# PSUM bank rotation of the natural-order score tiles (the row-maximum pass), with its waits on PE and the matching DVE reads

A Trainium2 kernel in raw Bass, reviewed for correctness before it was run.

## The reference

~~~python
import numpy as np
import jax
import jax.numpy as jnp
def _softmax(x, axis=-1):
    return jax.nn.softmax(x, axis=axis)
def _gelu(x):
    return jax.nn.gelu(x, approximate=True)
def _silu(x):
    return jax.nn.silu(x)
def _sigmoid(x):
    return jax.nn.sigmoid(x)
def _layernorm(x, axis=-1, eps=1e-05):
    m = jnp.mean(x, axis=axis, keepdims=True)
    v = jnp.var(x, axis=axis, keepdims=True)
    return (x - m) / jnp.sqrt(v + eps)
def _scatter_add(tgt, idx, src, axis=0):
    return tgt.at[idx].add(src)
def _segment_sum(src, seg, n):
    return jax.ops.segment_sum(src, seg, n)
kernel_name = 'mk_xattn_seq_d1_seqx_r4_954da3'
def setup_inputs(seed: int=0):
    np.random.seed(seed)
    _w = jnp.asarray
    def _rec_inputs():
        import jax
        import jax.numpy as jnp
        _rk = jax.random.key(seed)
        x = -0.0003929 + 0.9999 * jax.random.normal(jax.random.fold_in(_rk, 1), (16, 112, 1024), jnp.float32)
        _lenS = 112 - jax.random.randint(jax.random.fold_in(_rk, 7), (16,), 0, max(1, 112 // 4) + 1, jnp.int32)
        _lenS2 = 375 - jax.random.randint(jax.random.fold_in(_rk, 8), (16,), 0, max(1, 375 // 4) + 1, jnp.int32)
        _ctx_4096P = jax.random.normal(jax.random.fold_in(_rk, 11), (16, 16, 1024), jnp.float32)
        _ctx_4096c = jax.random.dirichlet(jax.random.fold_in(_rk, 511), 0.3 * jnp.ones((16,), jnp.float32), (16, 375))
        _ctx_4096t = jnp.einsum('bsk,bkd->bsd', _ctx_4096c, _ctx_4096P)
        _ctx_4096t = _ctx_4096t * jax.lax.rsqrt(jnp.mean(jnp.square(_ctx_4096t)) + 1e-12) * 0.953939
        ctx_4096 = 2.81802e-05 + 1.00001 * (_ctx_4096t + 0.3 * jax.random.normal(jax.random.fold_in(_rk, 611), (16, 375, 1024), jnp.float32))
        return (x, ctx_4096)
    x, ctx_4096 = _rec_inputs()
    def _L0_xattn_setup():
        import jax, jax.numpy as jnp
        import numpy as np
        H = 1024
        NH = 32
        NKV = 8
        HD = H // NH
        R = 16
        SCALING = 32.0 / 16.0
        def _lora_linear(x, W, A, B):
            return x @ W + SCALING * (x @ A @ B)
        key = jax.random.key(seed)
        ks = jax.random.split(key, 16)
        d = {'hidden_states': jax.random.normal(ks[0], (4, 256, H), jnp.float32), 'traces': jax.random.normal(ks[1], (4, 256, H), jnp.float32), 'Wq': jax.random.normal(ks[2], (H, H), jnp.float32) * 0.02, 'Aq': jax.random.normal(ks[3], (H, R), jnp.float32) * 0.02, 'Bq': jax.random.normal(ks[4], (R, H), jnp.float32) * 0.02, 'Wk': jax.random.normal(ks[5], (H, NKV * HD), jnp.float32) * 0.02, 'Ak': jax.random.normal(ks[6], (H, R), jnp.float32) * 0.02, 'Bk': jax.random.normal(ks[7], (R, NKV * HD), jnp.float32) * 0.02, 'Wv': jax.random.normal(ks[8], (H, NKV * HD), jnp.float32) * 0.02, 'Av': jax.random.normal(ks[9], (H, R), jnp.float32) * 0.02, 'Bv': jax.random.normal(ks[10], (R, NKV * HD), jnp.float32) * 0.02, 'Wo': jax.random.normal(ks[11], (H, H), jnp.float32) * 0.02, 'Ao': jax.random.normal(ks[12], (H, R), jnp.float32) * 0.02, 'Bo': jax.random.normal(ks[13], (R, H), jnp.float32) * 0.02}
        return d
    _L0_xattn_all = _L0_xattn_setup()
    _L0_xattn_in = {k: v for k, v in _L0_xattn_all.items() if k in ('Wq', 'Aq', 'Bq', 'Wk', 'Ak', 'Bk', 'Wv', 'Av', 'Bv', 'Wo', 'Ao', 'Bo')}
    del _L0_xattn_all
    return {'x': x, 'ctx_4096': ctx_4096, 'L0_xattn_Wq': _L0_xattn_in['Wq'], 'L0_xattn_Aq': _L0_xattn_in['Aq'], 'L0_xattn_Bq': _L0_xattn_in['Bq'], 'L0_xattn_Wk': _L0_xattn_in['Wk'], 'L0_xattn_Ak': _L0_xattn_in['Ak'], 'L0_xattn_Bk': _L0_xattn_in['Bk'], 'L0_xattn_Wv': _L0_xattn_in['Wv'], 'L0_xattn_Av': _L0_xattn_in['Av'], 'L0_xattn_Bv': _L0_xattn_in['Bv'], 'L0_xattn_Wo': _L0_xattn_in['Wo'], 'L0_xattn_Ao': _L0_xattn_in['Ao'], 'L0_xattn_Bo': _L0_xattn_in['Bo']}
def reference(x, ctx_4096, L0_xattn_Wq, L0_xattn_Aq, L0_xattn_Bq, L0_xattn_Wk, L0_xattn_Ak, L0_xattn_Bk, L0_xattn_Wv, L0_xattn_Av, L0_xattn_Bv, L0_xattn_Wo, L0_xattn_Ao, L0_xattn_Bo):
    import jax
    import jax.numpy as jnp
    def _L0_xattn_ref(hidden_states, traces, Wq, Aq, Bq, Wk, Ak, Bk, Wv, Av, Bv, Wo, Ao, Bo):
        import jax, jax.numpy as jnp
        import numpy as np
        H = 1024
        NH = 32
        NKV = 8
        HD = H // NH
        R = 16
        SCALING = 32.0 / 16.0
        def _lora_linear(x, W, A, B):
            return x @ W + SCALING * (x @ A @ B)
        bsz, q_len, _ = hidden_states.shape
        t_len = traces.shape[1]
        groups = NH // NKV
        q = _lora_linear(hidden_states, Wq, Aq, Bq).reshape(bsz, q_len, NH, HD)
        q = jnp.transpose(q, (0, 2, 1, 3))
        k = _lora_linear(traces, Wk, Ak, Bk).reshape(bsz, t_len, NKV, HD)
        v = _lora_linear(traces, Wv, Av, Bv).reshape(bsz, t_len, NKV, HD)
        k = jnp.transpose(k, (0, 2, 1, 3))
        v = jnp.transpose(v, (0, 2, 1, 3))
        k = jnp.repeat(k, groups, axis=1)
        v = jnp.repeat(v, groups, axis=1)
        scores = jnp.einsum('bhqd,bhtd->bhqt', q, k) / jnp.sqrt(jnp.asarray(HD, q.dtype))
        attn = jax.nn.softmax(scores, axis=-1)
        context = jnp.einsum('bhqt,bhtd->bhqd', attn, v)
        context = jnp.transpose(context, (0, 2, 1, 3)).reshape(bsz, q_len, H)
        out = _lora_linear(context, Wo, Ao, Bo)
        return hidden_states + out
    x = _L0_xattn_ref(x, ctx_4096, L0_xattn_Wq, L0_xattn_Aq, L0_xattn_Bq, L0_xattn_Wk, L0_xattn_Ak, L0_xattn_Bk, L0_xattn_Wv, L0_xattn_Av, L0_xattn_Bv, L0_xattn_Wo, L0_xattn_Ao, L0_xattn_Bo)
    return x
_drawn_inputs = setup_inputs
def setup_inputs(seed=0):
    import zlib
    import numpy as np
    out = dict(_drawn_inputs(seed))
    spreads = {}
    factors = {'L0_xattn_Aq': 8.0, 'L0_xattn_Bq': 8.0, 'L0_xattn_Ak': 8.0, 'L0_xattn_Bk': 8.0}
    for name, (base, spread) in spreads.items():
        noise = np.random.default_rng([zlib.crc32(name.encode()), seed]).standard_normal(out[name].shape)
        drawn = base * np.exp(spread * noise) if base else spread * noise
        out[name] = jnp.asarray(drawn.astype(out[name].dtype))
    for name, factor in factors.items():
        out[name] = (out[name] * factor).astype(out[name].dtype)
    return out
~~~

## The kernel before

This version passed the check below.

Parts that the change does not touch are left out, as marked.

~~~python
from contextlib import ExitStack
import concourse.bass as bass
from concourse import mybir
ALU = mybir.AluOpType
ACT = mybir.ActivationFunctionType
AX = mybir.AxisListType
F32 = mybir.dt.float32
F32R = mybir.dt.float32r
B, NQ, H = 16, 112, 1024
NT = 375
NH, NKV, HD = 32, 8, 32
R = 16
LORA = 32.0 / 16.0
P = 128
KC = H // P
HALVES = 2
JH = NKV // HALVES
RH = NH // NKV
QH = RH * NQ
KVW = NKV * HD
TC = 3
TR = NT // TC
NTE = NT + 1
QG = 4
GROUPS = B // QG
QS = 4
CTX_ROWS = (slice(0, 112), slice(112, 125))
SM = 1.0 / float(HD) ** 0.5
ROWS = B * NQ
OT = ROWS // P
BANK = 512
WBLK = H
assert TR * TC == NT and QH <= BANK and OT * P == ROWS and GROUPS * QG == B
STK = 3 * HD
NS = TC * JH
SUMS = 2 * JH
NN = JH * RH
STM = STK + 1
NAT = 0
STB = 2
TURN = 3
VA, VB = 4, 5
CTX = 6
DEN = 7
S_IN_DEN = (1, 3, 5, 7, 9, 11)
FOLD = 2
FOLD_O = 4
DENSE = 4
OUT = (6, 4)
PLAN = sorted(
# ... lines 51 to 54 left out
    + [(f"{kind}0", j, 0.53 + 0.045 * j) for kind in "EF" for j in range(JH)]
    + [(f"{kind}1", j, 0.82) for kind in "EF" for j in range(JH)],
    key=lambda item: item[2])
COST = {"S": QH, "P": 16 * QH, "N": NTE, "M": 2 * NQ, "V": 3 * KVW, "T": 2 * NT, "K": 2.7 * NTE,
        "W": 2 * BANK, "O": 6 * BANK, "Z": 3 * BANK}
LAG = 3
OLAG = 4
def half_order(h, has):
    dense = []
    if h == 0:
        for k in range(KC):
            dense += [("V", t, k) for t in range(TC) if "V" in has]
            dense += [("T", k - LAG, 0)] if "T" in has and k >= LAG else []
    if h == 1:
        for k in range(KC):
            dense += [("K", 0, k)] if "K" in has else []
            dense += [("T", KC - LAG + k // 2, 0)] if "T" in has and k % 2 == 0 and k // 2 < LAG else []
        dense += [("K", 1, k) for k in range(KC) if "K" in has]
    for name, first in (("W0", 0), ("W1", 4), ("W2", 8)):
        if name in has:
            for n in range(first, first + 4 if name != "W2" else KC + OLAG):
                dense += [("W", n, 0)] if n < KC else []
                dense += [("O", n - OLAG, 0)] if OLAG <= n < KC + OLAG else []
    if "W2" in has:
        dense += [("Z", m, k) for m in range(2) for k in range(KC)]
    need = {"S": "A", "P": "A", "D": "D", "A": "D", "I": "G", "J": "G", "N": "N", "M": "N",
            "E0": "K", "F0": "K", "E1": "K", "F1": "K"}
    plan = [item for item in PLAN if need[item[0]] in has]
    order, at = [], 0
    total = sum(COST.get(piece[0], 0) for piece in dense + plan)
    for piece in dense:
        while plan and plan[0][2] * total <= at:
            order.append((plan[0][0], plan[0][1], 0))
            at += COST.get(plan.pop(0)[0], 0)
        order.append(piece)
        at += COST[piece[0]]
        if piece[0] == "K" and piece[2] == KC - 1:
            early = [item for item in order if item[0] in (f"E{piece[1]}", f"F{piece[1]}")]
            order = [item for item in order if item not in early] + early
    order += [(kind, i, 0) for kind, i, _ in plan]
    for half in range(HALVES if "K" in has else 0):
        assert order.index(("K", half, KC - 1)) < order.index((f"E{half}", 0, 0))
    return order + [("E", 0, 0)]
def score_bank(i):
    return DEN if i in S_IN_DEN else STB
def at_least(eng, sem, n):
    if not isinstance(n, int) or n > 0:
        eng.wait_ge(sem, n)
def xattn_kernel(nc, x, ctxt, Wq, Aq, Bq, Wk, Ak, Bk, Wv, Av, Bv, Wo, Ao, Bo, out):
    stack = ExitStack()
    with stack:
        base = (nc.sbuf_base + 31) // 32 * 32
        limit = nc.sbuf_usable_end
        top = [base]
        def region(size):
            at = top[0]
            top[0] += (size + 31) // 32 * 32
            assert top[0] <= limit, (top[0], limit)
            return at
        def place(name, shape, dt, at):
            n = 4
            for s in shape[1:]:
                n *= s
            return nc.alloc_sbuf_tensor_at(name, shape, dt, offset=at), at + (n + 31) // 32 * 32
        r_small = region(512 + 128 + 128 + 2 * NQ * 4 + 512)
        r_ab = region(2 * 4 * H)
        r_w = region(2 * KC * H * 4)
        r_kv = region(4 * KC * KVW * 4)
        r_ct = region(2 * KC * QG * NQ * 4)
        r_cin = region(TC * H * 4)
        r_ks = region(2 * NKV * NTE * 4)
        r_v = region(2 * TC * KVW * 4)
        r_x = region(QG * H * 4 + 2 * QG * QH * 4)
        at = r_small
        ident, at = place("ident", [P, P], F32, at)
        ones, at = place("ones", [TR, HD], F32, at)
        maxima, at = place("maxima", [NQ, HALVES, JH * RH], F32, at)
        neg_max, at = place("neg_max", [JH * RH, HALVES, NQ], F32R, at)
        a_in, at = place("a_in", [P, KC, R], F32, at)
        a_dup, at = place("a_dup", [P, KC, 4, 32], F32, r_ab)
        b_in, at = place("b_in", [P, H], F32, at)
        wq_hi, at = place("wq_hi", [P, KC, H], F32R, r_w)
        wq_lo, at = place("wq_lo", [P, KC, H], F32R, at)
        at = r_w
        qst = [None, None]
        for par in range(2):
            qst[par], at = place(f"q_stack{par}", [P, NKV, QH], F32R, at)
        probs, at = place("probs", [TR, TC, JH, QH], F32, at)
        prob_sum, at = place("prob_sum", [TR, JH, QH], F32, at)
        den_sb, at = place("denominators", [P, QH], F32, at)
        den_rows, at = place("den_rows", [NH, NQ], F32, at)
# ... lines 146 to 155 left out
        xt_lo, at = place("xt_lo", [P, KC, QG * NQ], F32R, at)
        ct_hi, at = place("ct_hi", [P, KC, NTE], F32R, r_ct)
        ct_lo, at = place("ct_lo", [P, KC, NTE], F32R, r_ct + KC * QG * NQ * 4)
        ctx_in, at = place("ctx_in", [TR, TC, H], F32, r_cin)
        wo_hi, at = place("wo_hi", [P, KC, H], F32R, r_kv)
# ... lines 161 to 164 left out
        for par in range(2):
            kst[par], at = place(f"k_stack{par}", [P, NKV, NTE], F32R, at)
        at = r_v
        for par in range(2):
# ... lines 169 to 172 left out
        def staging(tag, at):
# ... lines 174 to 179 left out
            b_st, at = place(f"b_stack{tag}", [P, H], F32R, at)
            return raw, wsum, a_st, b_st, at
        raw1, wsum1, ast1, bst1, at = staging("_qkv", r_ks)
        assert at <= r_x
# ... lines 184 to 197 left out
        res[1], at = place("residual1", [P, H], F32, at)
        res[0], at = place("residual0", [P, H], F32, r_ks + NKV * NTE * 4)
        ps = stack.enter_context(nc.psum_tensor("ps", [P, 8, BANK], F32))
        q_scr = nc.dram_tensor("q_scratch", [2, B, HALVES, P, QH], F32, kind="Internal").ap()
        at_scr = nc.dram_tensor("attn_scratch", [P, KC, ROWS], F32, kind="Internal").ap()
        den_scr = nc.dram_tensor("den_scratch", [NH, ROWS], F32, kind="Internal").ap()
        inv_scr = nc.dram_tensor("inv_scratch", [NH, ROWS], F32, kind="Internal").ap()
        def sem(name):
            return stack.enter_context(nc.semaphore(name))
# ... lines 207 to 239 left out
        v_done = sem("v_done")
        v_set = sem("v_set")
        q_in = [[sem(f"q_in{h}{par}") for par in range(2)] for h in range(HALVES)]
        nat_done = sem("nat_done")
        max_done = sem("max_done")
        m_turned = sem("m_turned")
        m_neg = sem("m_neg")
# ... lines 247 to 271 left out
        def ct_bank(b, k):
            return NAT + k % 2 if isinstance(b, int) and b == 0 else TURN
        def q_bank(g, c):
            first = isinstance(g, int) and g == 0 and c in (2, 3)
            return CTX + c % 2 if first else DENSE + c % 2
        def natural(w):
            return w.rearrange("(k p) n -> k p n", p=P)
        W_ALL = [
            (Wq, Aq, Bq, H), (Wk, Ak, Bk, KVW), (Wv, Av, Bv, KVW), (Wo, Ao, Bo, H),
        ]
        W_O = 3
        FIRST_BLOCK = [0, KC, KC + 2, KC + 4, 2 * KC + 4]
        QKV_BLOCKS = FIRST_BLOCK[W_O]
        A_LOADS = [16, 32, 48, 48 + 16 * NKV]
        B_LOADS = [16 * 4 * (w + 1) for w in range(4)]
        RAW_LOADS = []
# ... lines 288 to 290 left out
        def lo_by_pool(g):
            return int(g % 2 == 1 and not KC <= g < QKV_BLOCKS)
        def lo_count(g):
            return sum(lo_by_pool(n) == lo_by_pool(g) for n in range(g + 1))
        def wait_lo(eng, g):
            eng.wait_ge(w_lo[lo_by_pool(g)], lo_count(g))
# ... lines 297 to 299 left out
        def w_block(w, n):
            if w == 0:
                return wq_hi[:, n, :], wq_lo[:, n, :]
            if w == W_O:
                return wo_hi[:, n, :], wo_lo[:, n, :]
            hi, lo = (wk_hi, wk_lo) if w == 1 else (wv_hi, wv_lo)
            return (t[:, 4 * n:4 * n + 4, :].rearrange("p k n -> p (k n)") for t in (hi, lo))
        def run_steps(eng, step, second_queries, wo_factors):
            full = ({"A", "D", "V", "T", "N", "Q"}, {"A", "D", "G", "T", "K", "C", "N", "Q"})
# ... lines 309 to 334 left out
        def _(sp):
# ... lines 336 to 353 left out
            def load_raw(w, n):
                W = W_ALL[w][0]
# ... lines 356 to 460 left out
            def step(pair, off, has):
                b = 2 * pair + off
                for h in range(HALVES):
# ... lines 464 to 469 left out
                    for kind, i, k in half_order(h, has[h]):
                        if kind == "A":
                            store_attn(b - 1 + h, 1 - h)
                        elif kind == "D":
                            if "G" in has[h]:
                                at_least(sp, den_stored, 16 * 2 * b)
                            store_den(sp, 2 * b + h - 1, b - 1 + h, 1 - h)
                            if "G" in has[h]:
# ... lines 478 to 487 left out
                        elif kind == "M":
                            sp.wait_ge(m_neg, 2 * (b + 1) + h + 1)
                            sp.dma_start(qst[(off + 1) % 2][STK:STM, h * JH:(h + 1) * JH, :].bitcast(F32)
                                         .rearrange("p j (r q) -> p (j r) q", r=RH),
                                         neg_max[:, h, :].bitcast(F32)).then_inc(m_in[h], 16)
# ... lines 493 to 517 left out
        def _(pool):
# ... lines 519 to 533 left out
            for par in range(2):
                pool.memset(kst[par][STK:STM, :, :].bitcast(F32), 1.0).then_inc(ones_row, 1)
                pool.wait_ge(ones_row, par + 1)
            pool.wait_ge(q_done, GROUPS * 2 * RH)
            for par, t in enumerate((ct_hi, ct_lo)):
                pool.memset(t[:, :, NT:NTE].bitcast(F32), 0.0).then_inc(ones_row, 1)
                pool.wait_ge(ones_row, par + 3)
            def step(pair, off, has):
                b = 2 * pair + off
                for h in range(HALVES):
                    n = 2 * b + h
                    for kind, i, k in half_order(h, has[h]):
                        if kind == "S" and JH <= i < 2 * JH:
                            j = i - JH
                            if j == 0:
                                at_least(pool, den_done, n)
                            pool.wait_ge(exp_done, NS * n + i + 1)
                            pool.tensor_tensor(prob_sum[:, j, :], probs[:, 0, j, :], probs[:, 1, j, :], ALU.add
# ... lines 552 to 562 left out
        def _(pe):
            pe.wait_ge(ident_set, 3)
            def mm3(dst, l_hi, l_lo, r_hi, r_lo, start, stop):
                pe.matmul(dst, l_hi, r_hi, start=start, stop=False)
                pe.matmul(dst, l_hi, r_lo, start=False, stop=False)
                return pe.matmul(dst, l_lo, r_hi, start=False, stop=stop)
            def turn_a(w, bank):
                if w:
                    pe.wait_ge(w_summed, FIRST_BLOCK[w])
                pe.wait_ge(a_placed, w + 1)
                for k in range(KC):
                    mm = pe.transpose(ps[:, bank + k // 4, (k % 4) * P:(k % 4 + 1) * P],
                                      a_dup[:, k, :, :].rearrange("p a r -> p (a r)"), ident[:, :])
                mm.then_inc(a_turned, 1)
            def fold(w, n, bank):
                g = FIRST_BLOCK[w] + n
# ... lines 579 to 585 left out
                for m in range(2):
                    if width == H:
                        mm = pe.matmul(ps[:, bank + m, :], a_st[:, n, :], b_st[:, m * BANK:(m + 1) * BANK],
                                       start=True, stop=True)
                    else:
                        for k in range(2):
                            mm = pe.matmul(ps[:, bank + m, k * KVW:(k + 1) * KVW], a_st[:, 4 * n + 2 * m + k, :],
                                           b_st[:, 0:KVW], start=True, stop=True)
                mm.then_inc(folded, 1)
            def turn_x(g, k):
                if k in (0, KC // 2):
                    pe.wait_ge(x_loaded[k // (KC // 2)], 16 * g + 16)
                at_least(pe, xt_lo_set, g * KC + k - 1)
                for b in range(QG):
                    mm = pe.transpose(ps[:, NAT + k % 2, b * NQ:(b + 1) * NQ], x_in[:, b, k * P:(k + 1) * P],
                                      ident[0:NQ, 0:NQ])
                mm.then_inc(xt_turned, 1)
            def q_piece(g, c, k):
                cols = slice(c * P, (c + 1) * P)
                return mm3(ps[:, q_bank(g, c), 0:QG * NQ], wq_hi[:, k, cols], wq_lo[:, k, cols],
                           xt_hi[:, k, :], xt_lo[:, k, :], k == 0, k == KC - 1)
            def q_chunk(g, c, after={}):
# ... lines 608 to 611 left out
                for k in range(KC):
                    if c == 0:
                        pe.wait_ge(xt_lo_set, g * KC + k + 1)
                    mm = q_piece(g, c, k)
                    if c == 2 * RH - 1:
                        if k == KC - 1:
                            mm.then_inc(q_done, 1)
                        if isinstance(g, int) and g == GROUPS - 1:
                            turn_ctx(0, k)
# ... lines 621 to 624 left out
                if c < 2 * RH - 1:
                    mm.then_inc(q_done, 1)
            def turn_ctx(b, k):
                if k == 0:
                    pe.wait_ge(ctx_loaded, 16 * len(CTX_ROWS) * (b + 1))
                bank = ct_bank(b, k)
                if bank != TURN:
                    at_least(pe, ct_lo_set, k - 1)
                elif k == 0:
                    pe.wait_ge(k_lo_set, NKV * b)
                else:
                    pe.wait_ge(ct_lo_set, b * KC + k)
                for t in range(TC):
                    mm = pe.transpose(ps[:, bank, t * TR:(t + 1) * TR], ctx_in[:, t, k * P:(k + 1) * P],
                                      ident[0:TR, 0:TR])
                mm.then_inc(ct_turned, 1)
            def q_first(k):
                wait_lo(pe, k)
                pe.wait_ge(xt_lo_set, k + 1)
                for c in range(4):
                    mm = q_piece(0, c, k)
                    if k == KC - 1:
                        mm.then_inc(q_done, 1)
            turn_a(0, FOLD)
            for k in range(KC):
# ... lines 650 to 671 left out
            def step(pair, off, has):
                b = 2 * pair + off
                cur, nxt = off % 2, (off + 1) % 2
                for h in range(HALVES):
                    n = 2 * b + h
                    m = 2 * (b + 1) + h
                    for kind, i, k in half_order(h, has[h]):
                        if kind == "V":
                            if k == 0 and i == 0:
                                at_least(pe, k_lo_set, NKV * (b + 1) + JH)
                            dst = ps[0:TR, VA + i // 2, (i % 2) * KVW:(i % 2 + 1) * KVW]
                            rows = slice(i * TR, (i + 1) * TR)
                            pe.matmul(dst, ct_hi[:, k, rows], wv_hi[:, k, :], start=(k == 0 and i != 1), stop=False,
                                      skip_group_check=True)
                            pe.matmul(dst, ct_hi[:, k, rows], wv_lo[:, k, :], start=False, stop=False,
                                      skip_group_check=True)
                            mm = pe.matmul(dst, ct_lo[:, k, rows], wv_hi[:, k, :], start=False,
                                           stop=(k == KC - 1), skip_group_check=True)
                            if k == KC - 1 and i >= 1:
                                mm.then_inc(v_done, 1)
                        elif kind == "T":
                            turn_ctx(b + 2, i)
                        elif kind == "K":
                            if k == 0:
                                at_least(pe, v_set, 2 * (b + 1) + 2)
                                if i == 1:
                                    pe.wait_ge(ct_lo_set, (b + 3) * KC)
                            if i == 0:
                                pe.wait_ge(ct_lo_set, (b + 2) * KC + k + 1)
                            cols = slice(i * P, (i + 1) * P)
                            mm = mm3(ps[:, (VA, TURN)[i], 0:NTE], wk_hi[:, k, cols], wk_lo[:, k, cols],
                                     ct_hi[:, k, :], ct_lo[:, k, :], k == 0, k == KC - 1)
                            if k == KC - 1:
                                mm.then_inc(k_done, 1)
                        elif kind == "S":
                            if i == 0:
                                pe.wait_ge(m_in[h], 16 * (b + 1))
                            same = [s for s in range(i) if score_bank(s) == score_bank(i)]
                            if i == 0:
                                at_least(pe, exp_done, NS * n - 1)
                            elif i == S_IN_DEN[0]:
                                at_least(pe, den_copied, n)
                            else:
                                pe.wait_ge(exp_done, NS * n + same[-1] + 1)
                            if i == S_IN_DEN[0] and isinstance(n, int) and n == 0:
                                pe.wait_ge(a_lo, W_O + 1)
                            g, c = h * JH + i % JH, i // JH
                            pe.matmul(ps[0:TR, score_bank(i), 0:QH], kst[cur][0:STM, g, c * TR:(c + 1) * TR],
                                      qst[cur][0:STM, g, :], start=True, stop=True).then_inc(st_done, 1)
                        elif kind == "N":
                            if i == 0:
                                pe.wait_ge(q_in[h][nxt], 48 * (pair + (off + 1) // 2 + 1))
                                pe.wait_ge(k_in[h][nxt], 16 * (pair + (off + 1) // 2 + 1))
                                pe.wait_ge(k_lo_set, JH * (m + 1))
                                at_least(pe, m_neg, m)
                            at_least(pe, max_done, NN * m + i - 1)
                            g, rr = h * JH + i // RH, i % RH
                            mm = pe.matmul(ps[0:NQ, NAT + i % 2, 0:NTE], qst[nxt][0:STK, g, rr * NQ:(rr + 1) * NQ],
                                           kst[nxt][0:STK, g, :], start=True, stop=True)
                            mm.then_inc(nat_done, 1)
                        elif kind == "M":
                            pe.wait_ge(max_done, NN * (m + 1))
                            pe.transpose(ps[0:JH * RH, NAT, 0:NQ], maxima[:, h, :], ident[0:NQ, 0:NQ]
                                         ).then_inc(m_turned, 1)
                        elif kind == "P":
                            pe.wait_ge(exp_done, NS * (n + 1))
                            at_least(pe, attn_set, n)
                            pe.wait_ge(v_set, 2 * (b + 1))
                            for c in range(TC):
                                for j in range(JH):
                                    g = h * JH + j
                                    mm = pe.matmul(ps[HD * j:HD * (j + 1), CTX, 0:QH],
                                                   v_sb[cur][:, c, g * HD:(g + 1) * HD], probs[:, c, j, :],
                                                   start=(c == 0), stop=(c == TC - 1))
                                mm.then_inc(pv_done, 1)
                            denominators(n)
                        elif kind == "W":
                            if i == 0:
                                pe.wait_ge(v_set, 2 * B)
                            fold(W_O, i, FOLD_O)
                        elif kind == "O":
                            if i == 0:
                                pe.wait_ge(at_lo_set, 1)
                                pe.wait_ge(m_neg, 2 * B)
                            wait_lo(pe, QKV_BLOCKS + i)
                            for m in range(2):
                                o_piece(0, m, i, NAT).then_inc(o_done, 1) if i == KC - 1 else o_piece(0, m, i, NAT)
                        elif kind == "Z":
                            if i == 0 and k == 0:
                                pe.wait_ge(at_lo_set, 2)
                                pe.wait_ge(w_summed, FIRST_BLOCK[4])
                            mm = o_piece(1, i, k, OUT[1])
                            if k == KC - 1:
                                mm.then_inc(o_done, 1)
            def o_piece(par, m, k, bank):
                cols = slice(m * BANK, (m + 1) * BANK)
                return mm3(ps[:, bank + m, :], at_hi[par][:, k, :], at_lo[par][:, k, :],
                           wo_hi[:, k, cols], wo_lo[:, k, cols], k == 0, k == KC - 1)
            def denominators(n):
                pe.wait_ge(psum_added, SUMS * (n + 1))
                for j in range(JH):
                    mm = pe.matmul(ps[HD * j:HD * (j + 1), DEN, 0:QH], ones[:, :], prob_sum[:, j, :],
                                   start=True, stop=True)
                mm.then_inc(den_done, 1)
            def wo_factors():
                turn_a(W_O, CTX)
            run_steps(pe, step, lambda: None, wo_factors)
            def tile(pair, par):
                t = 2 * pair + par
                pe.wait_ge(at_lo_set, t + 1)
                for m in range(2):
# ... lines 783 to 787 left out
                    for k in range(KC):
                        mm = o_piece(par, m, k, OUT[par])
                    mm.then_inc(o_done, 1)
            tile(1, 0)
            tile(1, 1)
# ... lines 793 to 796 left out
        def _(act):
            def ab_hi(w, bank):
                a_st, b_st = (ast2, bst2) if w == W_O else (ast1, bst1)
                width = W_ALL[w][3]
                act.wait_ge(b_loaded, B_LOADS[w])
                at_least(act, folded, FIRST_BLOCK[w])
                act.activation(b_st[:, 0:width], b_in[:, 0:width], ACT.Copy).then_inc(b_hi, 1)
                act.wait_ge(a_turned, w + 1)
# ... lines 805 to 812 left out
            def x_hi(g, k):
                act.wait_ge(xt_turned, g * KC + k + 1)
                act.activation(xt_hi[:, k, :], ps[:, NAT + k % 2, 0:QG * NQ], ACT.Copy).then_inc(xt_hi_set, 1)
            def q_hi(g, c):
                if c % 2 == 0:
                    at_least(act, q_stored[c // 2 % 2], 32 * (QS // 2 * g + c // 4))
                act.wait_ge(q_done, g * 2 * RH + c + 1)
                act.activation(qev_hi[:, :, c % RH, :],
                               ps[:, q_bank(g, c), 0:QG * NQ].rearrange("p (b q) -> p b q", b=QG), ACT.Copy
                               ).then_inc(q_hi_set, 1)
            def ctx_hi(b, k):
                act.wait_ge(ct_turned, b * KC + k + 1)
                act.activation(ct_hi[:, k, 0:NT], ps[:, ct_bank(b, k), 0:NT], ACT.Copy).then_inc(ct_hi_set, 1)
            def k_hi(b, half, j):
                act.wait_ge(k_done, 2 * b + half + 1)
                at_least(act, st_done, NS * (2 * (b - 2) + half + 1))
                act.activation(kst[b % 2][0:HD, half * JH + j, :], ps[HD * j:HD * (j + 1), (VA, TURN)[half], 0:NTE],
                               ACT.Copy).then_inc(k_hi_set, 1)
            ab_hi(0, FOLD)
# ... lines 832 to 860 left out
            def step(pair, off, has):
                b = 2 * pair + off
                cur, nxt = off % 2, (off + 1) % 2
                for h in range(HALVES):
                    n = 2 * b + h
                    m = 2 * (b + 1) + h
                    for kind, i, k in half_order(h, has[h]):
                        if kind == "V" and k == KC - 1 and i >= 1:
                            act.wait_ge(v_done, 2 * (b + 1) + i)
                            wide = 2 * KVW if i == 1 else KVW
                            c0 = 0 if i == 1 else 2
                            act.activation(v_sb[nxt][:, c0:i + 1, :].rearrange("p c n -> p (c n)"),
                                           ps[0:TR, VA + i // 2, 0:wide], ACT.Copy).then_inc(v_set, 1)
                        elif kind == "T":
                            ctx_hi(b + 2, i)
                        elif kind in ("E0", "E1"):
                            k_hi(b + 2, int(kind == "E1"), i)
                        elif kind == "S":
                            c, j = i // JH, i % JH
                            act.wait_ge(st_done, NS * n + i + 1)
                            at_least(act, pv_done, 3 * n + c - 2)
                            at_least(act, psum_added, SUMS * (n - 1) + j + 1 + (JH if c == 2 else 0))
                            act.activation(probs[:, c, j, :], ps[0:TR, score_bank(i), 0:QH], ACT.Exp, scale=SM
                                           ).then_inc(exp_done, 1)
                        elif kind == "D":
                            copy_den(n - 1)
                        elif kind == "M":
                            act.wait_ge(m_turned, m + 1)
                            at_least(act, m_in[h], 16 * (b + 1))
                            act.activation(neg_max[:, h, :], ps[0:JH * RH, NAT, 0:NQ], ACT.Copy, scale=-1.0
                                           ).then_inc(m_neg, 1)
                        elif kind == "W":
# ... lines 893 to 899 left out
            def copy_den(n):
                act.wait_ge(den_done, n + 1)
                at_least(act, den_stored, 16 * n)
                act.activation(den_sb[:, :], ps[:, DEN, 0:QH], ACT.Copy).then_inc(den_copied, 1)
            def split(pair, par):
                t = 2 * pair + par
                act.wait_ge(at_normal, t + 1)
                at_least(act, o_done, 2 * (t - 1))
                act.activation(at_hi[par][:, :, :], at_raw[par][:, :, :], ACT.Copy).then_inc(at_hi_set, 1)
            def store_tile(pair, par):
# ... lines 910 to 937 left out
        def _(dve):
            dve.memset(a_dup[:, :, :, :].rearrange("p k a r -> p (k a r)"), 0.0).then_inc(a_placed_pad, 1)
            dve.wait_ge(a_placed_pad, 1)
            def ab_place(w):
                dve.wait_ge(a_loaded, A_LOADS[w])
                at_least(dve, a_turned, w)
                for quad in range(4):
                    op = dve.tensor_copy(a_dup[:, :, quad, 0:R], a_in[:, :, :])
# ... lines 946 to 977 left out
            def block_lo(w, n):
                g = FIRST_BLOCK[w] + n
                if lo_by_pool(g):
                    return
                dve.wait_ge(w_hi, g + 1)
                hi, lo = w_block(w, n)
                dve.tensor_tensor(lo, (wsum2 if w == W_O else wsum1)[g % 2][:, :], hi, ALU.subtract
                                  ).then_inc(w_lo[0], 1)
            def x_lo(g, k):
                dve.wait_ge(xt_hi_set, g * KC + k + 1)
                dve.tensor_tensor(xt_lo[:, k, :], ps[:, NAT + k % 2, 0:QG * NQ], xt_hi[:, k, :], ALU.subtract
                                  ).then_inc(xt_lo_set, 1)
            def q_lo(g, c):
# ... lines 991 to 994 left out
            def ctx_lo(b, k):
                dve.wait_ge(ct_hi_set, b * KC + k + 1)
                dve.tensor_tensor(ct_lo[:, k, 0:NT], ps[:, ct_bank(b, k), 0:NT], ct_hi[:, k, 0:NT], ALU.subtract
                                  ).then_inc(ct_lo_set, 1)
            def k_lo(b, half, j):
                dve.wait_ge(k_hi_set, NKV * b + half * JH + j + 1)
                dve.tensor_tensor(kst[b % 2][2 * HD:3 * HD, half * JH + j, :],
                                  ps[HD * j:HD * (j + 1), (VA, TURN)[half], 0:NTE],
                                  kst[b % 2][0:HD, half * JH + j, :], ALU.subtract).then_inc(k_lo_set, 1)
            ab_place(0)
# ... lines 1005 to 1020 left out
            ab_place(2)
            q_lo(0, 5)
            ab_lo(2, FOLD)
            q_lo(0, 6)
            for k in range(KC):
                x_lo(1, k)
                if k in (0, 5):
                    block_sum(2, k // 5, FOLD)
                if k in (1, 6):
                    block_lo(2, k // 5)
            q_lo(0, 7)
            with dve.Fori(1, GROUPS - 1) as g:
                for c in range(2 * RH - 1):
                    q_lo(g, c)
                for k in range(KC):
                    x_lo(g + 1, k)
                q_lo(g, 2 * RH - 1)
            for c in range(2 * RH - 1):
                q_lo(GROUPS - 1, c)
            for k in range(KC):
                ctx_lo(0, k)
            q_lo(GROUPS - 1, 2 * RH - 1)
            ab_place(W_O)
            def invert(b):
                dve.wait_ge(den_in, 16 * (b + 1))
                at_least(dve, inv_stored, 16 * b)
                dve.reciprocal(inv_rows[:, :], den_rows[:, :]).then_inc(inv_set, 1)
            def copy_attn(b, n, h):
                dve.wait_ge(pv_done, TC * (n + 1))
                at_least(dve, attn_stored[h], 16 * b)
                dve.tensor_copy(attn[h][:, :, :].rearrange("p r q -> p (r q)"), ps[:, CTX, 0:QH]
                                ).then_inc(attn_set, 1)
            def step(pair, off, has):
                b = 2 * pair + off
                cur = off % 2
                for h in range(HALVES):
                    n = 2 * b + h
                    m = 2 * (b + 1) + h
                    for kind, i, k in half_order(h, has[h]):
                        if kind == "T":
                            ctx_lo(b + 2, i)
                        elif kind in ("F0", "F1"):
                            k_lo(b + 2, int(kind == "F1"), i)
                        elif kind == "N":
                            dve.wait_ge(nat_done, NN * m + i + 1)
                            dve.tensor_reduce(maxima[:, h, i:i + 1], ps[0:NQ, NAT + i % 2, 0:NT], AX.X,
                                              ALU.max).then_inc(max_done, 1)
                        elif kind == "I":
                            invert(b - 1)
                        elif kind == "A":
                            copy_attn(b - 1 + h, n - 1, 1 - h)
                        elif kind == "W":
                            block_sum(W_O, i, FOLD_O)
                            if i % 2 == 1:
                                block_lo(W_O, i - 1)
                            if i == OLAG - 1:
                                normalise(0, 0)
                                split(0, 0)
                        elif kind == "O" and i == 3:
                            normalise(0, 1)
                            split(0, 1)
                        elif kind == "Z" and (i, k) == (1, 0):
                            normalise(1, 0)
                            split(1, 0)
            def normalise(pair, par):
                dve.wait_ge(at_in[par], 16 * (pair + 1))
                dve.wait_ge(inv_in[par], 16 * JH * (pair + 1))
                dve.tensor_tensor(at_raw[par][:, :, :], at_raw[par][:, :, :], inv[par][:, :, :], ALU.mult
                                  ).then_inc(at_normal, 1)
            def split(pair, par):
                dve.wait_ge(at_hi_set, 2 * pair + par + 1)
                dve.tensor_tensor(at_lo[par][:, :, :], at_raw[par][:, :, :], at_hi[par][:, :, :], ALU.subtract
                                  ).then_inc(at_lo_set, 1)
            def add_residual(pair, par):
                t = 2 * pair + par
                dve.wait_ge(res_in[par], 16 * (pair + 1))
                for m in range(2):
                    dve.wait_ge(o_done, 2 * t + m + 1)
                    part = res[par][:, m * BANK:(m + 1) * BANK]
                    bank = NAT if isinstance(pair, int) and t == 0 else OUT[par]
                    dve.tensor_tensor(part, ps[:, bank + m, :], part, ALU.add).then_inc(o_added, 1)
            def wo_factors():
                ab_lo(W_O, CTX)
            run_steps(dve, step, lambda: None, wo_factors)
            copy_attn(B - 1, 2 * B - 1, 1)
            add_residual(0, 0)
            normalise(1, 1)
            add_residual(0, 1)
            split(1, 1)
            invert(B - 1)
            with dve.Fori(1, OT // 2 - 1) as pair:
# ... lines 1112 to 1117 left out
_INS = ['x', 'ctx_4096', 'L0_xattn_Wq', 'L0_xattn_Aq', 'L0_xattn_Bq', 'L0_xattn_Wk', 'L0_xattn_Ak', 'L0_xattn_Bk',
        'L0_xattn_Wv', 'L0_xattn_Av', 'L0_xattn_Bv', 'L0_xattn_Wo', 'L0_xattn_Ao', 'L0_xattn_Bo']
_OUTS = [((B, NQ, H), 'float32')]
def kernel(**inputs):
# ... lines 1122 to 1127 left out
    for name in _INS:
        a = _np.ascontiguousarray(inputs[name])
        arrays[f"in_{name}_dram"] = a
        args.append(nc.dram_tensor(f"in_{name}_dram", a.shape, _mybir.dt.from_np(a.dtype), kind="ExternalInput").ap())
    for i, (shape, dtype) in enumerate(_OUTS):
        dt = _mybir.dt.from_np(_np.dtype(dtype))
        args.append(nc.dram_tensor(f"out_{i}_dram", shape, dt, kind="ExternalOutput").ap())
    xattn_kernel(nc, *args)
    r = _run(nc, [arrays], core_ids=[0])
    return r.results[0]["out_0_dram"]
~~~

## The change

The natural-layout scores that feed the row maxima alternated between two PSUM banks, so PE could run only two matmuls ahead of DVE's `tensor_reduce`. In the second half of a batch step the value projection has already left bank `VB`, so that bank joins the rotation and PE can run three ahead. The reuse waits become a distance of two in half 0 and three in half 1. A wait on `v_set` guards the first use of `VB`, and waits already implied by the preceding `M` piece are dropped.

~~~diff
--- before.py
+++ after.py
@@ -96,8 +96,10 @@
         assert order.index(("K", half, KC - 1)) < order.index((f"E{half}", 0, 0))
     return order + [("E", 0, 0)]
 def score_bank(i):
     return DEN if i in S_IN_DEN else STB
+def natural_bank(h, i):
+    return (NAT, NAT + 1, VB)[i % 3] if h == 1 else NAT + i % 2
 def at_least(eng, sem, n):
     if not isinstance(n, int) or n > 0:
         eng.wait_ge(sem, n)
 def xattn_kernel(nc, x, ctxt, Wq, Aq, Bq, Wk, Ak, Bk, Wv, Av, Bv, Wo, Ao, Bo, out):
@@ -723,11 +725,14 @@
                                 pe.wait_ge(q_in[h][nxt], 48 * (pair + (off + 1) // 2 + 1))
                                 pe.wait_ge(k_in[h][nxt], 16 * (pair + (off + 1) // 2 + 1))
                                 pe.wait_ge(k_lo_set, JH * (m + 1))
                                 at_least(pe, m_neg, m)
-                            at_least(pe, max_done, NN * m + i - 1)
+                            if h == 1 and i == 2:
+                                pe.wait_ge(v_set, 2 * (b + 1) + 2)
+                            if i >= 2 + h:
+                                pe.wait_ge(max_done, NN * m + i - 1 - h)
                             g, rr = h * JH + i // RH, i % RH
-                            mm = pe.matmul(ps[0:NQ, NAT + i % 2, 0:NTE], qst[nxt][0:STK, g, rr * NQ:(rr + 1) * NQ],
+                            mm = pe.matmul(ps[0:NQ, natural_bank(h, i), 0:NTE], qst[nxt][0:STK, g, rr * NQ:(rr + 1) * NQ],
                                            kst[nxt][0:STK, g, :], start=True, stop=True)
                             mm.then_inc(nat_done, 1)
                         elif kind == "M":
                             pe.wait_ge(max_done, NN * (m + 1))
@@ -1062,9 +1067,9 @@
                         elif kind in ("F0", "F1"):
                             k_lo(b + 2, int(kind == "F1"), i)
                         elif kind == "N":
                             dve.wait_ge(nat_done, NN * m + i + 1)
-                            dve.tensor_reduce(maxima[:, h, i:i + 1], ps[0:NQ, NAT + i % 2, 0:NT], AX.X,
+                            dve.tensor_reduce(maxima[:, h, i:i + 1], ps[0:NQ, natural_bank(h, i), 0:NT], AX.X,
                                               ALU.max).then_inc(max_done, 1)
                         elif kind == "I":
                             invert(b - 1)
                         elif kind == "A":
~~~

## The check

The check is the build for the chip, then a run in the instruction-level simulator with its race detector on. The run must end, and the outputs must be finite and agree with the reference within bounds. The ways it can end:

A. it passes
B. a data race: two accesses to the same memory (SBUF, PSUM or DRAM) that nothing orders, a PSUM bank conflict among them
C. a semaphore race: a wait that different increments can meet, or an increment or clear that is not ordered with a wait and can change what the wait sees
D. deadlock or hang: instructions wait on each other for ever, whether the build finds the cycle, the simulator stops, or the run times out
E. NaN or inf turns up in an output or on the way
F. wrong values: finite, but they differ from the reference by more than the check allows
G. a read of memory that was never written or still holds another tile's data, or an access out of bounds
H. the build refuses the kernel: no space, an operand or instruction that the hardware rules do not allow, or a check of the builder such as low-precision accumulation
I. the chip stops the program with an error

## The review, before the run

**Rotation arithmetic.** In half 0 the bank is `NAT + i % 2`, and piece i waits for `NN*m + i - 1`, so the reduce of i-2 is finished. In half 1 the bank is `(NAT, NAT + 1, VB)[i % 3]`, and piece i >= 3 waits for `NN*m + i - 2`, so the reduce of i-3 is finished. Both distances are right. PE and DVE call the same `natural_bank(h, i)`.

**Dropped waits at i = 0 and 1.** The previous half's `M` on PE already waited for `max_done >= NN*(m)`. The `M` output in `NAT` is covered by `at_least(pe, m_neg, m)`. At m = 0 the old waits were skipped as well. Safe.

**V into VB, then N into VB.** V for batch b+1 is copied out by ACT, and the second copy brings `v_set` to 2(b+1)+2. The new wait at h = 1, i = 2 asks for exactly that. For b = -1 it is 2; for b = B-2 it is 32 = 2B. ACT makes these copies in half 0, and K already waits for the same count, so no cycle appears.

**N in VB, then the next step's V.** `M` follows all N pieces on PE and waits for `NN * (m + 1)`. The next half 0 is later in PE order. Safe. V's `start` at i = 2 clears only bank 5.

**K.** It uses `(VA, TURN)`, banks 4 and 3. No overlap in the steady loop.

**Other users of bank 5.** `FOLD_O = 4`, and `fold` writes `ps[:, bank + m, :]` for m = 0 and 1, which is banks 4 and 5. DVE's `block_sum(W_O, i, FOLD_O)` reads them back. The question is which half holds these pieces.
- `W0`, `W1` and `W2` are three separate halves. `W2` carries O 4..7 and Z, and fits the last attention half, step B-1 half 1. That puts `W1` in B-1 half 0 and `W0` in B-2 half 1.
- The waits agree. W at i = 0 waits for `v_set, 2 * B`, reached by V in step B-2 half 0. O at i = 0, in `W1`, waits for `m_neg, 2 * B`, reached by the last `M` in B-2 half 1.
- The N pieces for batch B-1, h = 1, must also run in B-2 half 1.

So four folds and the bank-5 N pieces i = 2, 5, 8, 11, 14 share one half. Before the change N used only banks 0 and 1 there.

**Fold, then N.** Take W_n with N(i), i = 2 mod 3, as the next bank-5 score tile. N(i) waits for the reduce of N(i-3), which precedes W_n in the common order. That says nothing about `block_sum` of W_n. At i = 2 the only wait is `v_set`. PE may overwrite bank 5 while DVE still reads the folded weights.

**N, then fold.** A later fold's visible protocol is the `folded`/`w_summed` handshake with the previous block sum. Nothing shown waits for `max_done` of the N tile just written into bank 5. `start=True` may overwrite scores DVE is still reducing.

**Interleaving.** Dense W pieces cost 4 × 1024 against about 18.8k of plan work, and `half_order` inserts them among S and N. A transitive order through ACT (W on ACT, then a later exp, then an S wait on PE) could cover some fold-to-N pairs. It does not obviously cover N-to-fold. The hidden PLAN lines could rescue this if every N falls after the folds with such a chain between them. The Trainium skill's page "PSUM — Partial Sum Buffer" treats a TensorE write against a VectorE read in the same bank and quadrant as a collision.

**Least trust.** `natural_bank` returning `VB` in the penultimate step's second half, beside `fold(W_O, i, FOLD_O)`.

**Other points.** The tile is 376 fp32 columns on 112 partitions, which fits a bank. Operand types are unchanged. `max_done` still has a single incrementing engine. No new memory is read unwritten.

Chances: A 0.10, B 0.80, C 0.01, D 0.02, E 0.01, F 0.04, G 0.01, H 0.005, I 0.005.

Forecast: B.

## The result

The version failed with a data race.

~~~text
PsumBankConflict: PSUM bank conflict (core 0): DVE READ(ps) and the earlier PE WRITE(ps) both use PSUM bank 5, partitions 0-31, and nothing orders them: the earlier instruction is PE instruction #4612 and engine DVE is only synchronized with PE instructions through #4610. Two engines may not access one 2048-byte PSUM bank within the same 32-partition quadrant at the same time, reads included and whether or not their bytes overlap (here partitions 0-127 on PE and 0-111 on DVE): the bank is one single-ported RAM per partition and the hardware does not arbitrate. On trn2 the NEFF runs to completion and NRT reports TRAINIUM_NC_ERROR_TYPE_PSUM_COLLISION (NRT_EXEC_COMPLETED_WITH_ERR, code 1004), a colliding read can return corrupted data and a colliding Activation or DVE write is mostly dropped; measured for every pairing of a PE write, an Activation read or write and a DVE read or write in one block, clean across quadrants and across banks. Order the two with a semaphore wait, or put them on different banks. (neuron-cc's scheduler fences such pairs, in a pass concourse does not run; Tile serializes the accesses to each PSUM bank.)
Prior Instruction I-7609 :  PE Matmult out=[dt.float32@ps_set+2560:[[4096, 128], [1, 512]]] in=[dt.float32r@b_stack_o_96_set+512:[[1024, 128], [1, 512]], dt.float32r@a_stack_o_95_set+128:[[1024, 128], [1, 128]]] start_tensor_calc=True stop_tensor_calc=True tile_size=(128, 128) tile_position=(0, 0)  update:S[folded]++1
Current Instruction I-12736 : DVE TensorReduce wait:S[nat_done]>=499 out=[dt.float32@maxima_51_set+18:[[32, 112], [1, 1]]] in=[dt.float32@ps_set+2560:[[4096, 112], [1, 375]]] op=AluOpType.max axis=AxisListType.X  update:S[max_done]++1
~~~

## The repair

A later version passed the same check. Against the failing version:

~~~diff
--- before.py
+++ after.py
@@ -91,20 +91,20 @@
         if piece[0] == "K" and piece[2] == KC - 1:
             early = [item for item in order if item[0] in (f"E{piece[1]}", f"F{piece[1]}")]
             order = [item for item in order if item not in early] + early
     order += [(kind, i, 0) for kind, i, _ in plan]
     for half in range(HALVES if "K" in has else 0):
         assert order.index(("K", half, KC - 1)) < order.index((f"E{half}", 0, 0))
     return order + [("E", 0, 0)]
 def score_bank(i):
     return DEN if i in S_IN_DEN else STB
-def natural_bank(h, i):
-    return (NAT, NAT + 1, VB)[i % 3] if h == 1 else NAT + i % 2
+def natural_banks(b, h):
+    return (NAT, NAT + 1, VB) if h == 1 and b < B - 2 else (NAT, NAT + 1)
 def at_least(eng, sem, n):
     if not isinstance(n, int) or n > 0:
         eng.wait_ge(sem, n)
 def xattn_kernel(nc, x, ctxt, Wq, Aq, Bq, Wk, Ak, Bk, Wv, Av, Bv, Wo, Ao, Bo, out):
     stack = ExitStack()
     with stack:
         base = (nc.sbuf_base + 31) // 32 * 32
         limit = nc.sbuf_usable_end
         top = [base]
@@ -715,29 +715,30 @@
                                 at_least(pe, den_copied, n)
                             else:
                                 pe.wait_ge(exp_done, NS * n + same[-1] + 1)
                             if i == S_IN_DEN[0] and isinstance(n, int) and n == 0:
                                 pe.wait_ge(a_lo, W_O + 1)
                             g, c = h * JH + i % JH, i // JH
                             pe.matmul(ps[0:TR, score_bank(i), 0:QH], kst[cur][0:STM, g, c * TR:(c + 1) * TR],
                                       qst[cur][0:STM, g, :], start=True, stop=True).then_inc(st_done, 1)
                         elif kind == "N":
+                            banks = natural_banks(b, h)
                             if i == 0:
                                 pe.wait_ge(q_in[h][nxt], 48 * (pair + (off + 1) // 2 + 1))
                                 pe.wait_ge(k_in[h][nxt], 16 * (pair + (off + 1) // 2 + 1))
                                 pe.wait_ge(k_lo_set, JH * (m + 1))
                                 at_least(pe, m_neg, m)
-                            if h == 1 and i == 2:
+                            if len(banks) == 3 and i == 2:
                                 pe.wait_ge(v_set, 2 * (b + 1) + 2)
-                            if i >= 2 + h:
-                                pe.wait_ge(max_done, NN * m + i - 1 - h)
+                            if m > 0 or i >= len(banks):
+                                at_least(pe, max_done, NN * m + i + 1 - len(banks))
                             g, rr = h * JH + i // RH, i % RH
-                            mm = pe.matmul(ps[0:NQ, natural_bank(h, i), 0:NTE], qst[nxt][0:STK, g, rr * NQ:(rr + 1) * NQ],
+                            mm = pe.matmul(ps[0:NQ, banks[i % len(banks)], 0:NTE], qst[nxt][0:STK, g, rr * NQ:(rr + 1) * NQ],
                                            kst[nxt][0:STK, g, :], start=True, stop=True)
                             mm.then_inc(nat_done, 1)
                         elif kind == "M":
                             pe.wait_ge(max_done, NN * (m + 1))
                             pe.transpose(ps[0:JH * RH, NAT, 0:NQ], maxima[:, h, :], ident[0:NQ, 0:NQ]
                                          ).then_inc(m_turned, 1)
                         elif kind == "P":
                             pe.wait_ge(exp_done, NS * (n + 1))
                             at_least(pe, attn_set, n)
@@ -1062,19 +1063,20 @@
                     n = 2 * b + h
                     m = 2 * (b + 1) + h
                     for kind, i, k in half_order(h, has[h]):
                         if kind == "T":
                             ctx_lo(b + 2, i)
                         elif kind in ("F0", "F1"):
                             k_lo(b + 2, int(kind == "F1"), i)
                         elif kind == "N":
                             dve.wait_ge(nat_done, NN * m + i + 1)
-                            dve.tensor_reduce(maxima[:, h, i:i + 1], ps[0:NQ, natural_bank(h, i), 0:NT], AX.X,
+                            banks = natural_banks(b, h)
+                            dve.tensor_reduce(maxima[:, h, i:i + 1], ps[0:NQ, banks[i % len(banks)], 0:NT], AX.X,
                                               ALU.max).then_inc(max_done, 1)
                         elif kind == "I":
                             invert(b - 1)
                         elif kind == "A":
                             copy_attn(b - 1 + h, n - 1, 1 - h)
                         elif kind == "W":
                             block_sum(W_O, i, FOLD_O)
                             if i % 2 == 1:
                                 block_lo(W_O, i - 1)
~~~

## Why

**Which trip.** The DVE wait is `nat_done>=499`. In the `N` branch that is `NN * m + i + 1` with NN = 16, and 499 = 16·31 + 3, so m = 31 and i = 2. From `m = 2 * (b + 1) + h`, h = 1 and b = 14 = B − 2. The output offset `maxima_51_set+18` agrees: 1·16 + 2 = 18. The input `ps_set+2560` is 5·512, bank 5, which is `(NAT, NAT + 1, VB)[2]`.

**The other party.** The PE matmul writes `ps_set+2560` from `a_stack_o_95_set+128` and `b_stack_o_96_set+512`, and updates `folded`. That is `fold(W_O, 1, FOLD_O)` at m = 1. `FOLD_O = 4` and the output is `ps[:, bank + m, :]`, so each fold fills banks 4 and 5.

**Order.** The fold comes after N(2) in PE order. PE completes matmuls in program order, so a fold ahead of N(2) would be covered by the `nat_done` wait. The tool says DVE is synchronized with PE only through #4610, and the fold is #4612. This fits N(2) as #4610 and the two matmuls of fold 1 as #4611 and #4612, though that numbering is an inference.

PE finishes the score tile in bank 5 and raises `nat_done`. It then goes on to the fold without waiting for `max_done` of that tile. Nothing makes the `tensor_reduce` of N(2) precede the fold. The next visible `max_done` wait on PE that covers that reduce is in N(5), `NN * m + i - 1 - h` = 499, and N(5) follows the fold.

Before the change N used only banks 0 and 1, so the fold needed no tie to `max_done`. The new `natural_bank` brought `VB` into the one half that has both `N` and `W` pieces.

**The repair.** `natural_banks(b, h)` keeps `VB` only for `h == 1 and b < B - 2`, so at b = 14 N returns to banks 0 and 1 while the folds use 4 and 5. This cures the fault: the two users no longer share a bank there. By that condition the earlier second halves keep three banks, and no `W` falls in them.

- The PE matmul and the DVE reduce both take `banks[i % len(banks)]`. They must change together.
- The wait `NN * m + i + 1 - len(banks)` is a necessary part. With two banks at h = 1, the failing version's distance of three would let PE overwrite an unreduced tile.
- `if len(banks) == 3 and i == 2` only keeps the `v_set` wait where `VB` is used.
- The waits restored for m > 0 at i = 0 and 1, and with three banks also at i = 2, have no part in this fault. The preceding `M` already waits for `NN * m`.

**Not settled.** The lines of `fold`, `block_sum`, `PLAN` and `run_steps` that are left out do not show whether the opposite order, N overwriting folded weights before `block_sum` reads them, also occurred. The run stopped at the first conflict. Whether the outputs would have been wrong is also open, because in exact arithmetic the maximum only shifts the softmax. Whether `b < B - 2` is ever evaluated inside a dynamic loop is not visible either. The repaired version passed.

## On a chip

Yes, where timing lets the two accesses meet. The Trainium skill's page "PSUM — Partial Sum Buffer" says a TensorE write against a VectorE read in one bank and quadrant at the same time raises `PSUM_COLLISION` (status 1004) and mostly gives the reader wrong data. By the code, even without a same-cycle collision, the fold's `start=True` matmul can replace the scores before the reduce reads them, so the row maximum would then be taken wholly or partly over folded weights; no hardware run is shown.

## The review in hindsight

The forecast was right. The deciding step was listing the other users of bank 5 and finding that `FOLD_O = 4` with `bank + m` reaches it. The review then placed the folds in time by counting `W2`, `W1` and `W0` back from the last half, with the waits `v_set, 2 * B` and `m_neg, 2 * B` in agreement: `W0` falls in step B − 2, half 1. The tool's counts confirm that half.

The paragraph "N, then fold" describes the reported conflict exactly: nothing shown makes the fold wait for `max_done` of the tile in bank 5. The review also listed the opposite direction, fold then N, and allowed that a chain through ACT could cover some of those pairs. The run does not show that one. Which direction came first could not be read with the `PLAN` lines left out.

## What to carry to other kernels

When a rotation gains a PSUM bank, list every user of that bank in every phase, including ranges written as base plus index, such as `bank + m`. Check the last trips separately, since work for the next phase may be interleaved only there. For each pair, look for an order in both directions: the new writer must wait for the old reader, and the old writer for the new reader. A reuse wait inside the rotation is counted for the rotation's own tiles; whether it also orders another user of the bank has to be checked.
